# A change to a kernel

A Trainium2 kernel in raw Bass. Each change is traced through the code before it is run; then its result is given, and at the end why.

## The kernel

This version passes the check below. Parts that the changes do not touch are left out, as marked.

~~~python
from contextlib import ExitStack
import numpy as np
import concourse.bass as bass
from concourse import mybir
F32 = mybir.dt.float32
BF16 = mybir.dt.bfloat16
ALU = mybir.AluOpType
ACT = mybir.ActivationFunctionType
AX = mybir.AxisListType
RMAX = bass.bass_isa.ReduceOp.max
C = 128; HW = 28; T = HW * HW; PW = HW + 2; HALF = T // 2; ROWS = HW // 2
TAPS = 9; RING = 4; ROUND = 1.5 * 2.0 ** 23; LEVELS = 15.0
# ... lines 13 to 16 left out
def conv_layers(nc, ai, x1, NP):
    with ExitStack() as ctx:
# ... lines 19 to 49 left out
        def _(sp):
            sp.dma_start(w0[:, :, :], ai["w0t"]).then_inc(s_ld, 16)
            sp.dma_start(w0_rows[:, :], ai["w0r"]).then_inc(s_st, 16)
            sp.dma_start(wq1[:, :, :], ai["w1t"]).then_inc(s_ld, 16)
            sp.dma_start(wq2[:, :, :], ai["w2t"]).then_inc(s_ld, 16)
            for n, k in enumerate(["gamma1", "gamma2", "beta1", "beta2", "mean1", "mean2", "var1", "var2"]):
                sp.dma_start(bn[:, n:n + 1], ai[k].rearrange("(c o) -> c o", o=1)).then_inc(s_ld, 16)
            sp.dma_start(xin[:, :, :], ai["x"][0:1].rearrange("a i c t -> c (a i) t")).then_inc(s_x, 16)
            with sp.Fori(0, NP - 1) as p:
                sp.wait_ge(s_x1, p + 1)
                sp.dma_start(xin[:, :, :], ai["x"][bass.ds(p + 1, 1)].rearrange("a i c t -> c (a i) t")).then_inc(s_x, 16)
                sp.wait_ge(s_o, 4 * p + 4)
                sp.dma_start(x1[bass.ds(p, 1)].rearrange("a i c t -> c (a i) t"), xout[:, :, :]).then_inc(s_st, 16)
            sp.wait_ge(s_o, 4 * NP)
            sp.dma_start(x1[NP - 1:NP].rearrange("a i c t -> c (a i) t"), xout[:, :, :]).then_inc(s_st, 16)
            sp.wait_ge(s_st, 16 * NP + 16)
        @block.gpsimd
        def _(pool):
# ... lines 68 to 75 left out
            pool.affine_select(out=onehot[:, :], in_=onehot[:, :], compare_op=ALU.not_equal, fill=1.0, base=-31, pattern=[[1, 63]], channel_multiplier=0).then_inc(s_pool, 1)
            g3 = group_avg[:, :].rearrange("p (g k) -> p g k", k=4)
            pool.affine_select(out=g3, in_=g3, compare_op=ALU.is_ge, fill=0.0, base=0, pattern=[[-4, 32], [0, 4]], channel_multiplier=1).then_inc(s_pool, 1)
            pool.wait_ge(s_pool, 8)
            pool.affine_select(out=g3, in_=g3, compare_op=ALU.is_ge, fill=0.0, base=3, pattern=[[4, 32], [0, 4]], channel_multiplier=-1).then_inc(s_pool, 1)
# ... lines 81 to 141 left out
        def _(act):
# ... lines 143 to 145 left out
            act.activation(w0_neg[:, :, :], w0[:, :, :], ACT.Copy, scale=-1.0).then_inc(s_wact, 1)
# ... lines 147 to 149 left out
            with act.Fori(0, NP) as p:
# ... lines 151 to 153 left out
                with act.Fori(0, 3) as dy:
                    with act.Fori(0, 3) as dx:
                        j = 9 * p + 3 * dy + dx
                        for r in range(32):
                            act.wait_ge(s_free, j * 32 + r + 1)
                            for g in range(VEC_SHARE[r], 4):
                                act.activation(ring[:, r % RING, g, :].rearrange("c (i h w) -> c i h w", i=2, h=HW), xn[:, :, bass.ds(dy, HW), bass.ds(dx, HW)], ACT.Relu,
                                               bias=w0_neg[:, bass.ds(3 * dy + dx, 1), 4 * r + g]).then_inc(s_ta, 1)
                for c in range(4):
                    act.wait_ge(s_c1, 4 * p + c + 1)
                    act.activation(act1[:, c, :], acc[:, c, 0:HALF], ACT.Relu, scale=bn_q[:, 0:1], bias=bn_shift[:, 0:1]).then_inc(s_a1, 1)
        @block.vector
        def _(dve):
# ... lines 167 to 197 left out
            with dve.Fori(0, NP) as p:
# ... lines 199 to 246 left out
                for c in range(4):
                    im, h = c // 2, c % 2
                    dve.wait_ge(s_c2, 4 * p + c + 1)
                    ins = dve.scalar_tensor_tensor(out=tmp[:, c, :].rearrange("c (h w) -> c h w", w=HW), in0=acc[:, c, 0:HALF].rearrange("c (h w) -> c h w", w=HW), scalar=bn_q[:, 1:2],
# ... lines 251 to 258 left out
                    dve.tensor_scalar(xout[:, im, h * HALF:(h + 1) * HALF], tmp[:, c, :], 1.0 / LEVELS, None, ALU.mult).then_inc(s_o, 1)
# ... lines 260 to 266 left out
NK = 16
SEG = [(196, 392), (98, 196), (49, 98), (0, 49)]
HALVES = [((196, 392), [0]), ((0, 196), [1, 2, 3])]
QUART = HALF // 2
ORDER = [0, 4, 1, 3, 2, 5, 6]
POS = {blk: pos for pos, blk in enumerate(ORDER)}
STEPS = {0: 32, 4: 16, 1: 32, 3: 16, 2: 32, 5: 7}
PER_STEP = {0: 1, 4: 2, 1: 1, 3: 2, 2: 1, 5: 5}
START = {blk: sum(STEPS[o] for o in ORDER[:POS[blk]]) for blk in ORDER}
# ... lines 276 to 283 stand in the diff
    n = 2 if wd > 512 else 1
    return wd, n, wd // n
def buffer_of(blk):
    return 0 if width(blk)[1] == 2 else 1
# ... lines 288 to 294 left out
for _blk, _k in SLOTS:
    SUMS.append((SUMS[-1] if SUMS else 0) + (4 * len(step_rows(_blk, _k)) if _blk < 5 else 1))
LEAD_DVE = RINGS - 1
LEAD_ACT = 3
USES = ["fill2", "fill3", "pt2a", "pt2b", "out2", "fill4", "pt3a", "pt3b", "out3", "fill5", "pt4a", "pt4b", "out4", "pt5a", "pt5b", "out5", "pt6a", "pt6b", "out6",
        "fill0a", "fill0b", "pt0a", "pt0b", "out0", "fill1a", "fill1b", "pt1a", "pt1b", "out1",
        "x0", "x1", "t0", "t1", "w0", "w1"]
# ... lines 302 to 317 stand in the diff
    with ExitStack() as ctx:
        sb = lambda n, s, d=F32: ctx.enter_context(nc.sbuf_tensor("t_" + n, s, d))
# ... lines 320 to 326 stand in the diff
        wa = sb("wa", [128, 128]); rw = sb("rw", [128, 8]); rb = sb("rb", [128, 8]); eb = sb("eb", [8, 128]); lower = sb("lower", [128, 8, 8])
        wqkv = sb("wqkv", [128, 384]); bqk = sb("bqk", [128, 2]); bv = sb("bv", [128, 128])
        ew = sb("ew", [128, 1024]); half7 = sb("half7", [128, NT])
        sg = sb("sg", [128, 16]); lw = sb("lw", [128, 12]); sm8 = sb("sm8", [128, 12]); coef = sb("coef", [128, 4, 16])
        tok2 = sb("tok", [128, 2, NT, 128]); nrm2 = sb("nrm", [128, 2, NT, 128]); tokA = sb("tok_after", [128, NT, 128])
        proj2 = sb("proj", [128, 2, TP]); nrmT = sb("nrmT", [128, TP]); nrmU = sb("nrmU", [128, 2 + 1024])
# ... lines 333 to 335 left out
        ATw = sum(T - 128 * i for i in range(NT)); ATp = ATw + TP - T
        DW = T + TP + NT * 129 + ATp
        side = sb("side", [128, DW])
        def carver(t, size):
            off = [0]
            def carve(shape, parts=128):
                n = int(np.prod(shape)); a = t[0:parts, off[0]:off[0] + n]; off[0] += n
                assert off[0] <= size
                if len(shape) == 1: return a
                names = "abcd"[:len(shape)]
# ... lines 346 to 352 stand in the diff
        carve = carver(side, DW)
        mm_ = carve([NK, 128]); mdif = carve([NK, 128]); mu = carve([3, 128])
        carve = carver(side, DW)
        logit = carve([NT, 8]); prob = carve([NT, 8]); gt = carve([NT, 8, 8]); eq = carve([NT, 8, 8]); gateT = carve([TP], 8)
        carve = carver(side, DW)
        qT = carve([T]); kT = carve([TP]); vaug = carve([NT, 129]); AT = carve([ATp])
        assert NT * 144 + TP <= 2 * T + NT * 129 + TP - T
        zq, zmin = AT[:, 0:T], AT[:, T:2 * T]
        nrmA = AT[:, 0:TP].rearrange("p (t c) -> p t c", c=128)
        ATo = [sum(T - 128 * k for k in range(i)) for i in range(NT)]
        psS = pb("psS", [128, 2, 2, 512]); psF = pb("psF", [128, 512]); psC = pb("psC", [128, 512]); psB = pb("psB", [128, 1024])
        psZ = psS[:, 1, 1, 0:HALF].rearrange("p (a t) -> p a t", a=2)
        class Ev:
            def __init__(self, name, k): self.s = sem(name); self.k = k
# ... lines 367 to 370 left out
        x_in = Ev("x_in", 16)
        lnv = Ev("ln_var", 3); lns = Ev("ln_rstd", 3); lnB = Ev("ln_out", 3); pBT = Ev("ln_turned", 3); eBT = Ev("ln_channels", 3)
        lnv0 = Ev("ln0_var", 1); lns0 = Ev("ln0_rstd", 1); lnB0 = Ev("ln0_out", 1); tok_in = Ev("tokens_ready", 2)
        sums = Ev("sums", SUMS[-1]); th = Ev("tanhs", NS); csum = Ev("corner_sum", 1); cth = Ev("corner_tanh", 1); pK = Ev("corner_scored", 1)
        Sev = Ev("scores_out", 7); mx = Ev("row_max", 7); ex = Ev("exps", 7); eP = Ev("probs", 7)
        pL = Ev("logits", 1); sub8 = Ev("logits_less_max", 1); exp8 = Ev("logits_exp", 1); gate = Ev("gates", 1); pGT = Ev("gates_turned", 1); eGT = Ev("gates_turned_out", 1)
        pEB = Ev("expert_bias", 1); eEB = Ev("expert_bias_added", 1); pY = Ev("expert_out", 14); eY = Ev("expert_added", 14)
        pQ = Ev("qk_made", 2); zm = Ev("qk_min", 2); zexp = Ev("qk_exp", 2); qk = Ev("qk", 2); pV = Ev("v_made", 1); eV = Ev("v", 1)
# ... lines 379 to 385 stand in the diff
            v = ev.k * b + k
            if not isinstance(v, int) or v > 0:
                e.wait_ge(ev.s, v)
        def use(name, b):
            j = USE[name]
            if isinstance(b, int) and b == -1: return j - USE["out1"]
            if isinstance(b, int) and b == NI: return len(USES) * b + j - OLD_USES
            return len(USES) * b + j - (OLD_USES - NEXT_USES)
        def in_step(slot, due, tracks):
            for n, track in enumerate(tracks):
                while due[n] is not None and due[n] <= slot:
                    due[n] = next(track, None)
        def passes(e, prologue, one_pass, last):
            prologue()
            for b in range(3): one_pass(b, b % 2)
            trips = (NI - 4) // 2
# ... lines 402 to 404 left out
            one_pass(NI - 1, 1)
            last()
        no = lambda b, value: isinstance(b, int) and b == value
        def run(tracks, body):
            due = [next(track, None) for track in tracks]
            in_step(-1, due, tracks)
            body(lambda slot: in_step(slot, due, tracks))
            in_step(999, due, tracks)
        def alone(step):
# ... lines 414 to 416 left out
        def _(sp):
            for dst, src in ((wa[:, :], ai["wa"]), (rw[:, :], ai["rw"]), (eb[:, :], ai["eb"]), (wqkv[:, :], ai["wqkv"]), (ew[:, :], ai["ew"]),
                             (rb[:, :], ai["rb"].partition_broadcast(128)), (bv[:, :], ai["bqkv"][256:384].partition_broadcast(128)),
                             (bqk[:, 0:1], ai["bqkv"][0:128].rearrange("(c o) -> c o", o=1)), (bqk[:, 1:2], ai["bqkv"][128:256].rearrange("(c o) -> c o", o=1)),
                             (vcol[:, :], ai["v"].rearrange("(c o) -> c o", o=1)),
                             (sg[:, :], ai["sigma"].partition_broadcast(128)), (lw[:, 0:4], ai["lw"].partition_broadcast(128)), (lw[:, 4:8], ai["gum"].partition_broadcast(128))):
                sp.dma_start(dst, src).then_inc(s_ld, 16)
            def load_x(b, p):
                W(sp, sums, 1, b - 1)
                sp.dma_start(proj2[:, p, 0:T], x1[bass.ds(b, 1)].rearrange("a c t -> c (a t)")).then_inc(x_in.s, 16)
            def mix_setup():
                for i in range(4):
                    if i:
                        sp.wait_ge(s_brf, i)
                    sp.dma_start(mp, ai["mp"][i].rearrange("k d e -> d k e")).then_inc(s_br, 16)
                    sp.dma_start(mm_, ai["mm"][i].rearrange("k d e -> d k e")).then_inc(s_br, 16)
                    sp.dma_start(mu, ai["mu"][i].rearrange("k d e -> d k e")).then_inc(s_br, 16)
                    sp.wait_ge(s_mrun, i + 1)
                    sp.dma_start(mixd[:, :, i, :].rearrange("n d e -> d n e"), mrun.rearrange("p a b c -> p (a b) c")).then_inc(s_mst, 16)
                sp.wait_ge(s_mst, 64)
            def store(d):
# ... lines 438 to 452 stand in the diff
                if not no(b, 0) and not no(b, 1): load_mix(b - 2)
            def prologue():
                sp.wait_ge(s_pc, 10)
                load_x(0, 0)
            def last():
                load_mix(NI - 2)
                load_mix(NI - 1)
                store(NI - 1)
            passes(sp, prologue, one_pass, last)
            W(sp, stored, 0, NI)
        @block.gpsimd
        def _(pool):
            pool.memset(ident[:, :], 0.0).then_inc(s_pc, 1)
# ... lines 466 to 469 left out
            pool.memset(proj2[:, :, T:TP], 0.0).then_inc(s_pc, 1)
            pool.memset(side[:, :], 0.0).then_inc(s_pc, 1)
            pool.memset(S[:, :, T:TP], 0.0).then_inc(s_pc, 1)
            pool.memset(S[:, 6, 768:T], 0.0).then_inc(s_pc, 1)
            pool.memset(nrmU[:, :], 0.0).then_inc(s_pc, 1)
            pool.wait_ge(s_pc, 10)
            pool.affine_select(out=ident[:, :], in_=ident[:, :], compare_op=ALU.not_equal, fill=1.0, base=0, pattern=[[-1, 128]], channel_multiplier=1).then_inc(s_pc, 1)
            pool.affine_select(out=vhot[:, :], in_=vhot[:, :], compare_op=ALU.not_equal, fill=1.0, base=-31, pattern=[[1, 63]], channel_multiplier=0).then_inc(s_pc, 1)
            pool.affine_select(out=causal[:, :], in_=causal[:, :], compare_op=ALU.is_ge, fill=0.0, base=0, pattern=[[1, 128]], channel_multiplier=-1).then_inc(s_pc, 1)
            pool.affine_select(out=lower[:, :, :], in_=lower[:, :, :], compare_op=ALU.is_gt, fill=0.0, base=0, pattern=[[1, 8], [-1, 8]], channel_multiplier=0).then_inc(s_pc, 1)
# ... lines 480 to 483 left out
            def one_pass(b, p, bb=None):
                if not no(b, 0):
                    for k in range(3): root(lnv, lns, k + 1, b - 1)
                if not no(b, NI - 1): root(lnv0, lns0, 1, b + 1)
            def last():
                for k in range(3): root(lnv, lns, k + 1, NI - 1)
            passes(pool, lambda: root(lnv0, lns0, 1, 0), one_pass, last)
        @block.tensor
        def _(pe):
# ... lines 493 to 501 left out
            def next_image(b, p, i):
                tok, nrm, proj = tok2[:, p], nrm2[:, p], proj2[:, p]
# ... lines 504 to 514 left out
                for h in range(2):
                    yield AT_NEXT["w"] + 2 * h
                    bank(f"w{h}", b)
                    pe.matmul(psF[:, 0:HALF], wa[:, :], proj[:, HALF * h:HALF * (h + 1)], start=True, stop=True).then_inc(s_fmade, 1)
            def fill(name, blk, b, ts):
# ... lines 520 to 530 left out
            def soft_old(blk, b, d, nrm):
                at = AT_OLD[blk]
                if blk < 6:
                    yield at["fill"]
                    W(pe, Sev, POS[blk] + 1, d)
                    fill(f"fill{blk}", blk, b, range(blk + 1, NT))
                yield at["pt"]
                W(pe, eP, blk + 1, d)
                turn_probs(f"pt{blk}a", blk, b, range(0, 4))
                yield at["pt"] + 2
                turn_probs(f"pt{blk}b", blk, b, range(4, 7))
                yield at["out"]
                attend(f"out{blk}", blk, b, nrm)
            def soft_new(blk, b, nrm):
                at = AT_NEW[blk]
                yield at["fill"]
                W(pe, Sev, POS[blk] + 1, b)
                fill(f"fill{blk}a", blk, b, range(blk + 1, blk + 5))
                yield at["fill"] + 2
                fill(f"fill{blk}b", blk, b, range(blk + 5, NT))
                yield at["pt"]
                W(pe, eP, blk + 1, b)
                turn_probs(f"pt{blk}a", blk, b, range(0, 4))
                yield at["pt"] + 2
                turn_probs(f"pt{blk}b", blk, b, range(4, 7))
                yield at["out"]
                attend(f"out{blk}", blk, b, nrm)
            def after(d):
                def ln(L):
                    W(pe, lnB, L + 1, d)
                    transposes(lambda t: nrmA[:, t, :], lambda t: psB[:, 128 * t:128 * t + 128], pBT.s)
                yield AT_LN[0] + LN_AT["turn"]
                W(pe, eR, 0, d)
                ln(0)
                yield AT_MOE["logits"]
                W(pe, eBT, 1, d)
                for t in tiles:
                    ins = pe.matmul(psB[:, 8 * t:8 + 8 * t], nrmT[:, 128 * t:128 * t + 128], rw[:, :], start=True, stop=True)
                ins.then_inc(pL.s, 1)
                yield AT_MOE["turn"]
                W(pe, gate, 1, d)
                transposes(lambda t: prob[:, t, :], lambda t: psB[0:8, 128 * t:128 * t + 128], pGT.s)
                yield AT_MOE["bias"]
                W(pe, eGT, 1, d)
                for t in tiles:
# ... lines 576 to 582 stand in the diff
                    pe.matmul(psB[:, 512 * h:512 * h + 512], nrmT[:, 128 * t:128 * t + 128], ew[:, 512 * h:512 * h + 512], start=True, stop=True).then_inc(pY.s, 1)
                yield AT_LN[1] + LN_AT["turn"]
                ln(1)
                for a, at in ((0, AT_LIN["q"]), (1, AT_LIN["k"])):
                    yield at
                    if a == 0: W(pe, eBT, 2, d)
                    else: W(pe, zm, 1, d)
                    for h in range(2):
                        ins = pe.matmul(psB[:, 512 * h:512 * h + HALF], wqkv[:, 128 * a:128 * a + 128], nrmT[:, HALF * h:HALF * (h + 1)], start=True, stop=True)
                    ins.then_inc(pQ.s, 1)
                yield AT_LIN["v"]
                W(pe, zm, 2, d)
                for t in tiles:
                    ins = pe.matmul(psB[:, 128 * t:128 * t + 128], nrmT[:, 128 * t:128 * t + 128], wqkv[:, 256:384], start=True, stop=True)
                ins.then_inc(pV.s, 1)
                for i in tiles:
                    yield AT_LIN["a"] + 2 * i
                    wd = T - 128 * i
                    if i == 0: W(pe, qk, 2, d); W(pe, eV, 1, d)
                    elif i < 4: W(pe, eAT, i, d)
                    else: W(pe, eAT, i - 1, d)
                    o = 0 if wd > 512 else 512 * (i % 2)
                    for c0 in range(0, wd, 512):
                        c1 = min(wd, c0 + 512)
# ... lines 607 to 613 stand in the diff
                        ins = pe.matmul(psB[:, 512 * (t % 2):512 * (t % 2) + 129], AT[:, ATo[i] + 128 * (t - i):ATo[i] + 128 * (t - i) + 128], vaug[:, i, :], start=(i == 0), stop=(i == t))
# ... lines 615 to 629 stand in the diff
                def autoregressive(half):
                    (t0, t1), branches = HALVES[half]
                    W(pe, out_ready, half, d)
                    for j in range(3):
                        for s in branches:
                            lo, hi = SEG[s]
# ... lines 636 to 672 stand in the diff
                    part(*args)
            def one_pass(b, p, bb=None):
                tracks = []
                if not no(b, 0):
# ... lines 677 to 684 stand in the diff
                        if k == 0: W(pe, Sev, (-2, 0)[pos] if pos < 2 else pos - 1, b)
                        wd, nch, w = width(blk)
                        rows = step_rows(blk, k)
                        W(pe, th, st + 1, b)
                        for n, r in enumerate(rows):
                            for h in range(nch):
                                for q in range(4):
                                    g0 = (q * len(rows) + n) * wd if blk == 5 else (4 * n + q) * wd
                                    ins = pe.matmul(psS[32 * q:32 * q + 32, buf, h, 0:w], vhot[:, 31 - r:63 - r], ring[:, st % RINGS, g0 + h * w:g0 + h * w + w],
                                                    start=(r == 0), stop=(r == 31), skip_group_check=True)
                        ins.then_inc(s_credit, 1)
                        step(st)
                    W(pe, cth, 1, b)
                    for r in range(TAIL):
                        ins = pe.matmul(psS[0:32, 1, 0, CORNER_AT:CORNER_AT + TAIL], vhot[:, 31 - r:63 - r], corner[:, TAIL * r:TAIL * (r + 1)], start=(r == 0), stop=(r == TAIL - 1), skip_group_check=True)
# ... lines 700 to 707 stand in the diff
            act.wait_ge(s_set, 2)
            act.activation(sm8[:, 4:8], sm8[:, 0:4], ACT.Exp).then_inc(s_setp, 1)
            act.activation(sg[:, :], sg[:, :], ACT.Sqrt).then_inc(s_setp, 1)
            act.wait_ge(s_setp, 2)
            act.activation(sg[:, :], sg[:, :], ACT.Sqrt).then_inc(s_setp, 1)
            def next_image(b, p):
                proj = proj2[:, p]
                for h, (lo, hi) in enumerate(((0, 512), (512, T))):
                    yield AT_NEXT["tev"] + 2 * h
                    act.wait_ge(s_fmade, use(f"t{h}", b))
                    act.activation(proj[:, lo:hi], psF[:, 0:hi - lo], ACT.Copy).then_inc(s_fread, 1)
                for h in range(2):
                    yield AT_NEXT["wev"] + 2 * h
                    act.wait_ge(s_fmade, use(f"w{h}", b))
                    act.activation(proj[:, HALF * h:HALF * (h + 1)], psF[:, 0:HALF], ACT.Copy).then_inc(s_fread, 1)
            def soft(blk, d, at):
                yield at["exp"]
                R = TOK_ROWS[blk]
                W(act, mx, blk + 1, d)
                act.activation(S[0:R, blk, 0:T], S[0:R, blk, 0:T], ACT.Exp, bias=small[0:R, blk:blk + 1], accum_out=small[0:R, 8 + blk:9 + blk]).then_inc(ex.s, 1)
            def after(d):
                def ln(L):
                    W(act, pBT, L + 1, d)
                    if L < 2: act.activation(nrmT[:, :], psB[:, 0:TP], ACT.Copy).then_inc(eBT.s, 1)
                    else: act.activation(nrmU[:, 2:2 + T], psB[:, 0:T], ACT.Copy).then_inc(eBT.s, 1)
                yield AT_LN[0] + LN_AT["evac"]
                ln(0)
                yield AT_MOE["exp"]
                W(act, sub8, 1, d)
                act.activation(prob[:, :, :], logit[:, :, :], ACT.Exp).then_inc(exp8.s, 1)
                yield AT_MOE["evac"]
                W(act, pGT, 1, d)
                act.activation(gateT[:, :], psB[0:8, 0:TP], ACT.Copy).then_inc(eGT.s, 1)
                yield AT_LN[1] + LN_AT["evac"]
                ln(1)
                for a, at in ((0, AT_LIN["eq"]), (1, AT_LIN["ek"])):
                    yield at
                    W(act, zm, a + 1, d)
# ... lines 746 to 755 stand in the diff
                    act.activation(res, psB[:, 0:T], ACT.Copy).then_inc(eR.s, 1)
                for u in range(4 * NK):
                    at = AT_STU["conv"] + 2 * u + 1
                    if at - 2 < AT_STU["resev"] <= at:
                        yield AT_STU["resev"]
# ... lines 761 to 774 stand in the diff
                        n = 4 * len(step_rows(blk, k)) * width(blk)[0]
                        W(act, sums, SUMS[st], b)
                        act.activation(ring[:, st % RINGS, 0:n], ring[:, st % RINGS, 0:n], ACT.Tanh).then_inc(th.s, 1)
                        step(st - LEAD_ACT)
                    W(act, csum, 1, b)
# ... lines 780 to 786 stand in the diff
        def _(dve):
            class Chain:
                n = 0; turn = None
                def do(self, ins): self.n += 1; ins.then_inc(dch, 1)
                def sync(self): dve.wait_ge(dch, self.n if self.turn is None else token_layers.K * self.turn + self.n)
# ... lines 792 to 842 left out
            def evac(blk, b):
# ... lines 844 to 847 left out
                dve.tensor_copy(S[0:R, blk, 128 * blk:T].rearrange("p (h w) -> p h w", h=nch), psS[0:R, buffer_of(blk), 0:nch, o:o + w]).then_inc(Sev.s, 1)
# ... lines 849 to 855 left out
            def filled(name, blk, b, lo, hi):
                dve.wait_ge(s_fmade, use(name, b))
                dve.tensor_copy(S[:, lo:hi, 128 * blk:128 * blk + 128], psF[:, 0:128 * (hi - lo)].rearrange("p (t c) -> p t c", c=128)).then_inc(s_fread, 1)
            def rowmax(blk, b, d, name):
# ... lines 860 to 862 left out
                dve.tensor_reduce(small[0:R, blk:blk + 1], S[0:R, blk, 0:T], AX.X, ALU.max, negate=True).then_inc(mx.s, 1)
            def scale(blk, d):
# ... lines 865 to 867 left out
                dve.tensor_scalar(S[0:R, blk, 0:T], S[0:R, blk, 0:T], small[0:R, 16 + blk:17 + blk], None, ALU.mult).then_inc(eP.s, 1)
            def turned(name, blk, b, lo, hi):
                R = TOK_ROWS[blk]
                dve.wait_ge(s_fmade, use(name, b))
                dve.tensor_copy(PT[:, lo:hi, 0:R], psF[:, 0:128 * (hi - lo)].rearrange("p (t c) -> p t c", c=128)[:, :, 0:R]).then_inc(s_fread, 1)
            def add_attended(name, blk, b, tok):
                R = TOK_ROWS[blk]
                dve.wait_ge(s_fmade, use(name, b))
                dve.tensor_tensor(tok[0:R, blk, :], tok[0:R, blk, :], psF[0:R, 0:128], ALU.add).then_inc(s_fread, 1)
            def soft_old(blk, b, d, tok):
                at = AT_OLD[blk]
                if blk < 6:
                    yield at["rowmax"]
                    filled(f"fill{blk}", blk, b, blk + 1, NT)
                    rowmax(blk, b, d, f"fill{blk}")
                    if blk == 5: rowmax(6, b, d, "fill5")
                    yield at["scale"]
                    scale(blk, d)
                    if blk == 5: scale(6, d)
                yield at["pt"] + 1
                turned(f"pt{blk}a", blk, b, 0, 4)
                yield at["pt"] + 3
                turned(f"pt{blk}b", blk, b, 4, 7)
                yield at["out"] + 1
                add_attended(f"out{blk}", blk, b, tok)
# ... lines 893 to 907 left out
            def ln(at, tok, nrm, d, k, evs, free):
# ... lines 909 to 925 left out
            def next_image(b, p, i):
                tok, nrm = tok2[:, p], nrm2[:, p]
                yield AT_NEXT["tok"]
                dve.wait_ge(s_fmade, use("x0", b))
                dve.tensor_copy(tok[:, 0:4, :], psF[:, 0:512].rearrange("p (t c) -> p t c", c=128)).then_inc(s_fread, 1)
                yield AT_NEXT["tok"] + 2
                dve.wait_ge(s_fmade, use("x1", b))
                dve.tensor_copy(tok[:, 4:7, :], psF[:, 0:384].rearrange("p (t c) -> p t c", c=128)).then_inc(s_fread, 1)
# ... lines 934 to 937 left out
            def after(d, b, p):
                tok = tok2[:, p]
# ... lines 940 to 943 left out
                yield from ln(AT_LN[0], tok, nrmA, d, 1, (lnv, lns, lnB), attention_added)
                yield AT_MOE["bias_add"]
                W(dve, pL, 1, d)
                pl = psB[:, 0:56].rearrange("p (t e) -> p t e", e=8)
# ... lines 948 to 951 left out
                yield AT_MOE["rank"]
# ... lines 953 to 958 left out
                yield AT_MOE["rank2"]
                c.link(dve.tensor_tensor(eq[:, :, :, :], other, mine, ALU.is_equal))
                c.link(dve.tensor_tensor(eq[:, :, :, :], eq[:, :, :, :], lower[:, :, :].unsqueeze(1).to_broadcast([128, NT, 8, 8]), ALU.mult))
                c.link(dve.tensor_tensor(gt[:, :, :, :], gt[:, :, :, :], eq[:, :, :, :], ALU.add))
                yield AT_MOE["gate"]
# ... lines 964 to 968 left out
                dve.tensor_tensor(prob[:, :, :], prob[:, :, :], bc(small[:, 40:47]), ALU.mult).then_inc(gate.s, 1)
                yield AT_MOE["bias_used"]
                W(dve, pEB, 1, d)
                W(dve, pR, 0, d)
                dve.tensor_tensor(tokA[:, :, :], tok[:, :, :], psB[:, 0:TP].rearrange("p (t c) -> p t c", c=128), ALU.add).then_inc(eEB.s, 1)
# ... lines 974 to 980 stand in the diff
                    if i: W(dve, eY, i, d)
                    for e in range(4):
                        ins = dve.scalar_tensor_tensor(out=tokA[0:R, t, :], in0=psB[0:R, 512 * h + 128 * e:512 * h + 128 * e + 128], scalar=prob[0:R, t, 4 * h + e:4 * h + e + 1], in1=tokA[0:R, t, :], op0=ALU.mult, op1=ALU.add)
                        if e < 3: c.link(ins)
# ... lines 985 to 988 left out
                yield from ln(AT_LN[1], tokA, nrmA, d, 2, (lnv, lns, lnB), experts_added)
                v2 = lambda x: x.rearrange("p (h w) -> p h w", h=2)
                for a, at_z, at_out in ((0, AT_LIN["zq"], AT_LIN["qout"]), (1, AT_LIN["zk"], AT_LIN["kout"])):
                    yield at_z
                    W(dve, pQ, a + 1, d)
                    c.link(dve.tensor_scalar(v2(zq), psB[:, :].rearrange("p (h w) -> p h w", h=2)[:, :, 0:HALF], bqk[:, a:a + 1], None, ALU.add))
                    dve.tensor_scalar(zmin, zq, 0.0, None, ALU.min).then_inc(zm.s, 1)
                    yield at_out
                    W(dve, zexp, a + 1, d)
                    dve.scalar_tensor_tensor(out=(qT, kT[:, 0:T])[a], in0=zq, scalar=0.0, in1=zmin, op0=ALU.max, op1=ALU.add).then_inc(qk.s, 1)
                    W(dve, qk, a + 1, d)
                yield AT_LIN["vout"]
                W(dve, pV, 1, d)
                c.do(dve.tensor_tensor(vaug[:, :, 0:128], psB[:, 0:TP].rearrange("p (t c) -> p t c", c=128), bv[:, :].unsqueeze(1).to_broadcast([128, NT, 128]), ALU.add))
                c.sync()
                dve.memset(vaug[:, :, 128:129], 1.0).then_inc(eV.s, 1)
                for i in tiles:
                    yield AT_LIN["a"] + 2 * i + 1
                    wd = T - 128 * i; R = TOK_ROWS[i]
                    W(dve, pAT, i + 1, d)
                    o = 0 if wd > 512 else 512 * (i % 2)
                    ins = dve.tensor_tensor(AT[:, ATo[i]:ATo[i] + R], psB[:, o:o + R], causal[:, 0:R], ALU.mult)
                    if wd > R:
                        c.link(ins)
# ... lines 1013 to 1019 stand in the diff
                    c.link(dve.reciprocal(small[0:R, 48 + t:49 + t], small[0:R, 48 + t:49 + t]))
                    dve.scalar_tensor_tensor(out=tokA[0:R, t, :], in0=psB[0:R, o:o + 128], scalar=small[0:R, 48 + t:49 + t], in1=tokA[0:R, t, :], op0=ALU.mult, op1=ALU.add).then_inc(eN.s, 1)
                def linear_added():
                    W(dve, eN, 7, d)
                    c.do(dve.memset(pad[:, 3:4], 0.0))
                yield from ln(AT_LN[2], tokA, nrmA, d, 3, (lnv, lns, lnB), linear_added)
            def spectral_out(d, half):
                yield AT_STU["out"][half]
                t0, t1 = HALVES[half][0]
                W(dve, eR, 1, d)
                W(dve, pZ, 2 * NK * (half + 1), d)
                r2 = res[:, 2 * t0:2 * t1].rearrange("p (t a) -> p a t", a=2)
                dve.tensor_tensor(r2, r2, psZ, ALU.add).then_inc(out_ready.s, 1)
            seen = {}
            def one_pass(b, p, bb=None):
                if bb is not None and c.turn is None: c.turn = bb; seen["at"] = c.n
                if bb is None and c.turn is not None:
                    K = c.n - seen["at"]
                    assert K == token_layers.K, K
                    c.turn = None; c.n = seen["at"] + K * ((NI - 4) // 2)
                proj = proj2[:, p]
                tracks = [evacs(b)]
                if not no(b, 0):
                    tracks += [last_evacs(b - 1)] + [soft_old(blk, b, b - 1, tok2[:, 1 - p]) for blk in range(2, 7)]
                tracks += [soft_new(blk, b, tok2[:, p]) for blk in range(2)]
                if not no(b, NI - 1): tracks.append(next_image(b, 1 - p, b + 1))
                if not no(b, 0): tracks.append(after(b - 1, b, 1 - p))
                if not no(b, 0) and not no(b, 1):
                    if not no(b, 2): tracks.append(spectral_out(b - 3, 1))
                    tracks.append(spectral_out(b - 2, 0))
                if no(b, 0): tracks.append(mix_setup())
                def body(step):
                    dve.wait_ge(s_fread, use("w1", b - 1))
                    for st, (blk, k) in enumerate(SLOTS):
                        rows = step_rows(blk, k); wd = T - 128 * blk
                        v = NS * b + st + 1 - RINGS
                        if not isinstance(v, int) or v > 0: dve.wait_ge(s_credit, v)
                        if blk < 5:
                            for n, r in enumerate(rows):
                                for q in range(4):
                                    i = 128 * blk + 32 * q + r; g = 4 * n + q
                                    dve.tensor_scalar(ring[:, st % RINGS, g * wd:(g + 1) * wd], proj[:, 128 * blk:T], proj[:, i:i + 1], None, ALU.add).then_inc(sums.s, 1)
# ... lines 1062 to 1085 left out
def kernel(**inputs):
# ... lines 1087 to 1094 left out
    toep = phi.reshape(32, 128 + HALF)[:, 127 - _np.arange(128)[:, None] + _np.arange(HALF + 1)[None, :]].transpose(1, 0, 2)
# ... lines 1096 to 1118 left out
~~~

## The check

Each version is built for the chip and then run in the instruction-level simulator with its race detector on. The run must end, and the outputs must be finite and agree with the reference within bounds. A version can fail by a data race, a semaphore race, a deadlock, NaN or inf, wrong values, a read of memory that it has not written, or a refusal by the build. The simulator fills memory that was never written with NaN and refuses most reads of bytes that still belong to an earlier tile. The race detector takes semaphore waits and drains, with what follows from them, as order. Queue order serves between TensorE's matmuls and transposes, except in the row-tile case below; on another engine it does not order a compute instruction's write after an earlier compute instruction's read, whatever the distance. It also counts as data races, when nothing orders them, two engines on one PSUM bank and 32-partition quadrant, reads included; two matmuls from different row tiles of one tiling mode into one bank and quadrant; and two Pool instructions in which different Q7 cores both read or both write the same 16 partitions, the cores being counted from each operand's start partition. A wait on an engine's compute instruction covers its earlier compute instructions. Most reads of SBUF or PSUM bytes last written under another tensor's name are refused, padding included.

## Change 1, to the kernel above

~~~diff
--- before.py
+++ after.py
@@ -276,8 +276,8 @@
 NS = START[6]
 CORNER_AT = 480
 MIXES = 4
-FILTS = 4
-UTS = 3
+FILTS = 3
+UTS = 4
 LN_EPS = 1e-5
 def width(blk):
     wd = T - 128 * blk
@@ -302,16 +302,15 @@
 USE = {name: j + 1 for j, name in enumerate(USES)}
 OLD_USES = USE["out6"]; NEXT_USES = 6
 AT_EVAC = 1
-AT_OLD = {2: dict(fill=0, rowmax=1, exp=2, scale=3, pt=4, out=8), 3: dict(fill=2, rowmax=3, exp=4, scale=5, pt=12, out=16),
-          4: dict(fill=10, rowmax=11, exp=12, scale=13, pt=20, out=24), 5: dict(fill=18, rowmax=19, exp=20, scale=21, pt=26, out=30), 6: dict(pt=32, out=36)}
-AT_NEW = {0: dict(fill=38, rowmax=41, exp=42, scale=43, pt=44, out=48), 1: dict(fill=82, rowmax=85, exp=86, scale=87, pt=88, out=92)}
+AT_OLD = {2: dict(fill=1, rowmax=2, exp=3, scale=4, pt=5, out=9), 3: dict(fill=3, rowmax=4, exp=5, scale=6, pt=13, out=17),
+          4: dict(fill=11, rowmax=12, exp=13, scale=14, pt=21, out=25), 5: dict(fill=19, rowmax=20, exp=21, scale=22, pt=27, out=31), 6: dict(pt=33, out=37)}
+AT_NEW = {0: dict(fill=39, rowmax=42, exp=43, scale=44, pt=45, out=49), 1: dict(fill=83, rowmax=86, exp=87, scale=88, pt=89, out=93)}
 LN_AT = dict(stats=0, aggr=1, norm=3, turn=4, evac=5)
-AT_LN = [38, 71, 107]
-AT_MOE = dict(logits=44, bias_add=45, exp=46, rank=47, rank2=48, gate=49, turn=50, evac=51, bias=52, bias_used=53, y=54)
-AT_LIN = dict(q=77, zq=78, eq=79, qout=80, k=79, zk=80, ek=81, kout=82, v=81, vout=82, a=83, n=98)
-AT_STU = dict(u=0, uev=1, res=14, resev=16, conv=3, ar=[5, 71], out=[70, 1])
-MIX_LAG = 4
-AT_NEXT = dict(x=98, tok=99, ln=113, t=117, tev=118, w=121, wev=122)
+AT_LN = [39, 69, 105]
+AT_MOE = dict(logits=45, bias_add=46, exp=47, rank=48, rank2=49, gate=50, turn=51, evac=52, bias=53, bias_used=54, y=55)
+AT_LIN = dict(q=77, zq=78, eq=79, qout=80, k=79, zk=80, ek=81, kout=82, v=81, vout=82, a=83, n=97)
+AT_STU = dict(u=124, uev=126, res=15, resev=16, conv=1, mix=7, ar=[5, 71], out=[70, 1])
+AT_NEXT = dict(x=99, tok=100, ln=111, t=115, tev=116, w=119, wev=120)
 AT_MIX = [2, 34, 66, 98]
 def token_layers(nc, ai, x1, out_dram, NI):
     mixd = nc.dram_tensor("mix_scratch", (2 * NK, 128, 4, 128), F32, kind="Internal").ap()
@@ -320,7 +319,7 @@
         pb = lambda n, s, d=F32: ctx.enter_context(nc.psum_tensor("t_" + n, s, d))
         sem = lambda n: ctx.enter_context(nc.semaphore("t_" + n))
         TW = HALF + 1
-        WORK = FILTS * TW + MIXES * 512 + 1024 + UTS * HALF + T
+        WORK = FILTS * 2 * TW + MIXES * 512 + 2048 + UTS * HALF + T
         work = sb("filter_work", [128, WORK])
         mixu = sb("mixu", [128, 4, 3, 128])
         ident = sb("ident", [128, 128]); causal = sb("causal", [128, 128]); vhot = sb("vhot", [128, 63]); vcol = sb("vcol", [128, 1])
@@ -346,7 +345,7 @@
                 return a.rearrange(f"p ({' '.join(names)}) -> p {' '.join(names)}", **{c: s for c, s in zip(names, shape)})
             return carve
         carve = carver(work, WORK)
-        toep = carve([FILTS, TW]); mixr = carve([MIXES, 4, 128]); U = carve([2, 4, 128]); UT = carve([UTS, HALF]); res = carve([T])
+        toep = carve([FILTS, 2, TW]); mixr = carve([MIXES, 4, 128]); U2 = carve([2, 2, 4, 128]); UT = carve([UTS, HALF]); res = carve([T])
         carve = carver(work, WORK)
         mp = carve([NK, 128]); mrun = carve([NK, 2, 128])
         msum = mp
@@ -379,7 +378,7 @@
         pAT = Ev("pairs", 7); eAT = Ev("pairs_out", 7); pN = Ev("lin_out", 7); eN = Ev("lin_added", 7)
         pU = Ev("times_turned", 2); eU = Ev("times", 1); pR = Ev("rest_turned", 1); eR = Ev("rest", 1); pC = Ev("filtered", 64); eC = Ev("filtered_out", 64); pZ = Ev("mixed", 64)
         out_ready = Ev("out_ready", 2); stored = Ev("stored", 16)
-        filt_in = [Ev(f"filter_in{i}", 16 * 4 * NK // FILTS) for i in range(FILTS)]
+        filt_in = Ev("filters_in", 16 * 2 * NK)
         mix_in = [Ev(f"mix_in{i}", 16 * 4 * NK // MIXES) for i in range(MIXES)]
         block = ctx.enter_context(nc.Block())
         def W(e, ev, k, b):
@@ -438,15 +437,20 @@
                 W(sp, out_ready, 2, d)
                 sp.dma_start(out_dram[bass.ds(d, 1)].rearrange("a c t -> c (a t)"), res).then_inc(stored.s, 16)
             def load_mix(d):
-                for u in range(4 * NK):
-                    half, n = divmod(u, 2 * NK)
+                def filters(j):
+                    half, n = divmod(2 * j, 2 * NK)
+                    cols = HALVES[half][0][1] + 1
+                    W(sp, pC, 2 * (j - FILTS) + 2, d)
+                    if j: W(sp, filt_in, 16 * j, d)
+                    sp.dma_start(toep[:, j % FILTS, :, 0:cols], ai["toep"][:, n:n + 2, 0:cols]).then_inc(filt_in.s, 16)
+                filters(0)
+                for m in range(4 * NK):
+                    half, n = divmod(m, 2 * NK)
                     m0, m1 = HALVES[half][1][0], HALVES[half][1][-1] + 1
-                    W(sp, pC, u - FILTS + 1, d)
-                    cols = HALVES[half][0][1] + 1
-                    sp.dma_start(toep[:, u % FILTS, 0:cols], ai["toep"][:, n, 0:cols]).then_inc(filt_in[u % FILTS].s, 16)
-                    W(sp, pZ, u - MIXES + 1, d)
-                    sp.dma_start(mixr[:, u % MIXES, m0:m1, :], mixd[n, :, m0:m1, :]).then_inc(mix_in[u % MIXES].s, 16)
-                    if u == MIXES - 1 and not no(d, 0): store(d - 1)
+                    if m % 2 == 0 and m + 2 < 4 * NK: filters(m // 2 + 1)
+                    W(sp, pZ, m - MIXES + 1, d)
+                    sp.dma_start(mixr[:, m % MIXES, m0:m1, :], mixd[n, :, m0:m1, :]).then_inc(mix_in[m % MIXES].s, 16)
+                    if m == MIXES - 1 and not no(d, 0): store(d - 1)
             def one_pass(b, p, bb=None):
                 if not no(b, NI - 1): load_x(b + 1, 1 - p)
                 if no(b, 0): mix_setup()
@@ -576,7 +580,7 @@
                     ins = pe.matmul(psB[:, 128 * t:128 * t + 128], gateT[:, 128 * t:128 * t + 128], eb[:, :], start=True, stop=True)
                 ins.then_inc(pEB.s, 1)
                 for i in range(14):
-                    yield AT_MOE["y"] + i
+                    yield AT_MOE["y"] + i // 2 * 2
                     t, h = i // 2, i % 2
                     if i < 2: W(pe, eEB, 1, d)
                     else: W(pe, eY, i - 1, d)
@@ -607,7 +611,7 @@
                         ins = pe.matmul(psB[:, o + c0:o + c1], kT[:, 128 * i:128 * i + 128], qT[:, 128 * i + c0:128 * i + c1], start=True, stop=True)
                     ins.then_inc(pAT.s, 1)
                 for t in tiles:
-                    yield AT_LIN["n"] + t
+                    yield AT_LIN["n"] + t // 2 * 2
                     if t == 0: W(pe, eAT, 7, d)
                     if t >= 2: W(pe, eN, t - 1, d)
                     for i in range(t + 1):
@@ -615,15 +619,17 @@
                     ins.then_inc(pN.s, 1)
                 yield AT_LN[2] + LN_AT["turn"]
                 ln(2)
-            def spectral(d):
+            def turn_u(d):
+                yield AT_STU["u"]
+                W(pe, eBT, 3, d)
+                for par in range(2):
+                    for i in range(4):
+                        c0 = 2 + par + 256 * i
+                        ins = pe.transpose(psB[:, 512 * par + 128 * i:512 * par + 128 * i + 128], nrmU[:, c0:c0 + 255:2], ident[:, :])
+                    ins.then_inc(pU.s, 1)
+            def spectral(d, p):
+                U = U2[:, p]
                 sums2 = lambda lo, hi, t0: psZ[:, :, lo - t0:hi - t0]
-                def turn_u():
-                    W(pe, eBT, 3, d)
-                    for par in range(2):
-                        for i in range(4):
-                            c0 = 2 + par + 256 * i
-                            ins = pe.transpose(psB[:, 512 * par + 128 * i:512 * par + 128 * i + 128], nrmU[:, c0:c0 + 255:2], ident[:, :])
-                        ins.then_inc(pU.s, 1)
                 def turn_res():
                     W(pe, eU, 1, d)
                     transposes(lambda t: tokA[:, t, :], lambda t: psB[:, 128 * t:128 * t + 128], pR.s)
@@ -636,37 +642,35 @@
                             c0 = 2 - j + 2 * lo
                             pe.matmul(sums2(lo, hi, t0), mixu[:, s, j, :], nrmU[:, c0:c0 + 2 * (hi - lo)].rearrange("p (t a) -> p a t", a=2), start=(j == 0 and s == branches[0]), stop=False, skip_group_check=True)
                 def conv(u):
-                    half, n = divmod(u, 2 * NK)
+                    j, par = divmod(u, 2)
+                    half, n = divmod(2 * j, 2 * NK)
                     (t0, t1), _ = HALVES[half]
-                    W(pe, filt_in[u % FILTS], 16 * (u // FILTS + 1), d)
+                    if par == 0: W(pe, filt_in, 16 * (j + 1), d)
                     W(pe, eC, u, d)
+                    out = psC[:, 0:HALF].rearrange("p (f t) -> p f t", f=2)
                     tiles_in = [i for i in range(4) if 128 * i < t1]
-                    for par in range(2):
-                        src = par if n < NK else 1 - par
-                        shift = 1 if (n >= NK and par == 0) else 0
-                        for i in tiles_in:
-                            c0 = max(t0, 128 * i)
-                            o = QUART * par - t0
-                            ins = pe.matmul(psC[:, o + c0:o + t1], U[:, src, i, :], toep[:, u % FILTS, 1 - shift + c0 - 128 * i:1 - shift + t1 - 128 * i],
-                                            start=(par == 0 and i == 0), stop=(par == 1 and i == tiles_in[-1]), skip_group_check=True)
+                    src = par if n < NK else 1 - par
+                    shift = 1 if (n >= NK and par == 0) else 0
+                    for i in tiles_in:
+                        c0 = max(t0, 128 * i)
+                        ins = pe.matmul(out[:, :, c0 - t0:t1 - t0], U[:, src, i, :], toep[:, j % FILTS, :, 1 - shift + c0 - 128 * i:1 - shift + t1 - 128 * i],
+                                        start=(i == 0), stop=(i == tiles_in[-1]), skip_group_check=True)
                     ins.then_inc(pC.s, 1)
-                def mixin(u):
-                    half, n = divmod(u, 2 * NK)
+                def mixin(m):
+                    j, f = divmod(m, 2)
+                    half, n = divmod(m, 2 * NK)
                     (t0, t1), branches = HALVES[half]
-                    W(pe, mix_in[u % MIXES], 16 * (u // MIXES + 1), d)
-                    W(pe, eC, u + 1, d)
+                    W(pe, mix_in[m % MIXES], 16 * (m // MIXES + 1), d)
+                    W(pe, eC, 2 * j + 2, d)
                     for s in branches:
                         lo, hi = SEG[s]
-                        ins = pe.matmul(sums2(lo, hi, t0), mixr[:, u % MIXES, s, :], UT[:, u % UTS, :].rearrange("p (a t) -> p a t", a=2)[:, :, lo - t0:hi - t0],
+                        ins = pe.matmul(sums2(lo, hi, t0), mixr[:, m % MIXES, s, :], UT[:, 2 * j % UTS:2 * j % UTS + 2, QUART * f + lo - t0:QUART * f + hi - t0],
                                         start=False, stop=(n == 2 * NK - 1), skip_group_check=True)
                     ins.then_inc(pZ.s, 1)
-                yield AT_STU["u"]
-                turn_u()
                 todo = [(AT_STU["res"], 0, turn_res, ())]
                 todo += [(AT_STU["ar"][half], 1, autoregressive, (half,)) for half in range(2)]
                 for u in range(4 * NK):
-                    at = AT_STU["conv"] + 2 * u
-                    todo += [(at, 3, conv, (u,)), (at + MIX_LAG, 2, mixin, (u,))]
+                    todo += [(AT_STU["conv"] + 2 * u, 3, conv, (u,)), (AT_STU["mix"] + 2 * u, 2, mixin, (u,))]
                 for at, _, part, args in sorted(todo, key=lambda x: x[:2]):
                     yield at
                     if part is conv and args == (0,): W(pe, eU, 1, d)
@@ -677,8 +681,8 @@
                     tracks += [soft_old(blk, b, b - 1, nrm2[:, 1 - p]) for blk in range(2, 7)]
                 tracks += [soft_new(blk, b, nrm2[:, p]) for blk in range(2)]
                 if not no(b, NI - 1): tracks.append(next_image(b, 1 - p, b + 1))
-                if not no(b, 0): tracks.append(after(b - 1))
-                if not no(b, 0) and not no(b, 1): tracks.append(spectral(b - 2))
+                if not no(b, 0): tracks += [after(b - 1), turn_u(b - 1)]
+                if not no(b, 0) and not no(b, 1): tracks.append(spectral(b - 2, p))
                 def body(step):
                     for st, (blk, k) in enumerate(SLOTS):
                         buf = buffer_of(blk); pos = POS[blk]
@@ -700,8 +704,8 @@
                     ins.then_inc(pK.s, 1)
                 run(tracks, body)
             def last():
-                run([soft_old(blk, NI, NI - 1, nrm2[:, 1]) for blk in range(2, 7)] + [after(NI - 1), spectral(NI - 2)], alone)
-                run([spectral(NI - 1)], alone)
+                run([soft_old(blk, NI, NI - 1, nrm2[:, 1]) for blk in range(2, 7)] + [after(NI - 1), turn_u(NI - 1), spectral(NI - 2, 0)], alone)
+                run([spectral(NI - 1, 1)], alone)
             passes(pe, lambda: run([next_image(-1, 0, 0)], alone), one_pass, last)
         @block.scalar
         def _(act):
@@ -746,10 +750,11 @@
                     act.activation(zmin, zmin, ACT.Exp).then_inc(zexp.s, 1)
                 yield AT_LN[2] + LN_AT["evac"]
                 ln(2)
-            def spectral(d):
+            def turn_u(d, p):
                 yield AT_STU["uev"]
                 W(act, pU, 2, d)
-                act.activation(U[:, :, :, :], psB[:, :].rearrange("p (a b c) -> p a b c", a=2, b=4), ACT.Copy).then_inc(eU.s, 1)
+                act.activation(U2[:, p], psB[:, :].rearrange("p (a b c) -> p a b c", a=2, b=4), ACT.Copy).then_inc(eU.s, 1)
+            def spectral(d):
                 def residual():
                     W(act, pR, 1, d)
                     W(act, stored, 0, d)
@@ -761,14 +766,14 @@
                         residual()
                     yield at
                     W(act, pC, u + 1, d)
-                    W(act, pZ, u - UTS + 1, d)
+                    W(act, pZ, u // 2 * 2 - 2, d)
                     act.activation(UT[:, u % UTS, :], psC[:, 0:HALF], ACT.Copy).then_inc(eC.s, 1)
             def one_pass(b, p, bb=None):
                 tracks = []
                 if not no(b, 0): tracks += [soft(blk, b - 1, dict(AT_OLD[blk], exp=AT_OLD[min(blk, 5)]["exp"])) for blk in range(2, 7)]
                 tracks += [soft(blk, b, AT_NEW[blk]) for blk in range(2)]
                 if not no(b, NI - 1): tracks.append(next_image(b, 1 - p))
-                if not no(b, 0): tracks.append(after(b - 1))
+                if not no(b, 0): tracks += [after(b - 1), turn_u(b - 1, 1 - p)]
                 if not no(b, 0) and not no(b, 1): tracks.append(spectral(b - 2))
                 def body(step):
                     for st, (blk, k) in enumerate(SLOTS):
@@ -780,7 +785,7 @@
                     act.activation(corner[:, :], corner[:, :], ACT.Tanh).then_inc(cth.s, 1)
                 run(tracks, body)
             def last():
-                run([soft(blk, NI - 1, dict(AT_OLD[blk], exp=AT_OLD[min(blk, 5)]["exp"])) for blk in range(2, 7)] + [after(NI - 1), spectral(NI - 2)], alone)
+                run([soft(blk, NI - 1, dict(AT_OLD[blk], exp=AT_OLD[min(blk, 5)]["exp"])) for blk in range(2, 7)] + [after(NI - 1), turn_u(NI - 1, 1), spectral(NI - 2)], alone)
                 run([spectral(NI - 1)], alone)
             passes(act, lambda: run([next_image(-1, 0)], alone), one_pass, last)
         @block.vector
@@ -974,7 +979,7 @@
                 W(dve, gate, 1, d)
                 W(dve, eEB, 1, d)
                 for i in range(14):
-                    yield AT_MOE["y"] + i + 1
+                    yield AT_MOE["y"] + i // 2 * 2 + 1
                     t, h = i // 2, i % 2
                     R = TOK_ROWS[t]
                     W(dve, pY, i + 1, d)
@@ -1013,7 +1018,7 @@
                         ins = dve.tensor_copy(AT[:, ATo[i] + R:ATo[i] + wd], psB[:, o + R:o + wd])
                     ins.then_inc(eAT.s, 1)
                 for t in tiles:
-                    yield AT_LIN["n"] + t + 1
+                    yield AT_LIN["n"] + t // 2 * 2 + 1
                     R = TOK_ROWS[t]; o = 512 * (t % 2)
                     W(dve, pN, t + 1, d)
                     c.link(dve.tensor_scalar(small[0:R, 48 + t:49 + t], psB[0:R, o + 128:o + 129], 1e-6, None, ALU.add))
~~~

### Trace

1. Hunks in order.
   - Constants: `FILTS` 4→3, `UTS` 3→4.
   - Slot tables: `AT_OLD`, `AT_NEW`, `AT_LN`, `AT_STU` and others shift; `mix=7` replaces `MIX_LAG`.
   - `WORK`, `toep` and `U2`: `toep` slots hold two filters; `U` becomes two parities.
   - `filt_in`: one event of 512 per image instead of four.
   - `load_mix`: filters are loaded in pairs, 32 loads per image.
   - PE expert and `lin` loops: two items per slot.
   - PE `turn_u`: moves one pass earlier. `conv(u)` covers two filters for one parity (`psC`, `pC`); `mixin(m)` reads two `UT` slots.
   - ACT: `turn_u` writes `U2[:, p]`; the `UT` wait becomes `pZ` at `u // 2 * 2 - 2`.
   - DVE: expert and `lin` slots follow the PE.

2. Carving. `toep` takes 3·2·393, `mixr` 4·512, `U2` 2·2·512 = 2048, `UT` 4·392 and `res` 784, which is exactly `WORK`. Growth is 786 + 1024 + 392 = 2202 floats, 8808 bytes per partition. The other allocations are partly left out, so no total can be formed.

3. `conv` shapes. Half 0: t0=196, t1=392, tiles 0..3. Tile 0 has c0=196 and writes `out[:, :, 0:196]` for both filters with start, so all 392 columns begin there; later tiles cover suffixes. The toep slice ends at most at 393, and `cols` is 393. Half 1 uses tiles 0 and 1, and `cols` is 197. 392 fp32 columns fit one bank. A pair n, n+1 with n even never straddles `NK` = 16, so one `src` and `shift` serve both. The operands are legal.

4. `UT`. ACT at u=4 writes slot 0 after `pZ` 2, so mixins 0 and 1, readers of slots 0 and 1, are done. u=5 has the same wait. Across images 64 % 4 = 0; u=0 also waits `pC` 1 of the new image, and conv 0 is issued after mixin 63 on PE. The Trainium skill says matmuls complete in program order. No conflict here.

5. Can conv, ACT and mixin block each other? Mixin m at slot 7+2m needs `eC` 2j+2, from conv 2j+1 at slot 4j+3, issued earlier. ACT u=4 needs mixin 1 at slot 9; conv 5, which waits for ACT u=4, sits at slot 11. SP's filters(m/2+1) waits `pC` m-2, earlier than mixin m. No cycle appears.

6. `U2`. Pass b: `turn_u(b-1, 1-p)` writes half 1-p at slots 124/126 while `spectral(b-2, p)` reads half p. The next pass reads what was written, with conv 0 waiting `eU` 1. At the end `U2[:, 1]` is written for NI-1 and read by `spectral(NI-1, 1)`. `nrmU` is rewritten by ln(2), whose evacuation waits on PE transposes issued after `autoregressive(1)` at slot 71. `psB` is handed on by `turn_res` waiting `eU`, and `ln(0)` waiting `eR`. These hold.

7. `filt_in`. Load j first waits `16*j` of image d, so each load is issued only after the previous one has landed and one semaphore counts unambiguously. conv waits 16·(j+1). For d → d+1 the base is 512·d = 16·32·d, consistent.

8. Reuse of `toep` slots inside an image. Load j waits `pC` 2(j-3)+2. For j=3 that is 2: convs 0 and 1, which read slot 0, are done. j=31 waits 58: convs 56 and 57 (j=28, slot 1) are done. Correct.

9. Reuse across images: does the count still name the right occupant? 32 % 3 = 2, so slots restart out of phase. At the end of image d-1, j=29 is in slot 2, j=30 in slot 0, j=31 in slot 1. Load j=0 of image d waits 64d-4, that is convs through u=59, but slot 0 is read by u=60 and 61. Load j=1 waits 64d-2, through u=61, but slot 1 is read by u=62 and 63. Load j=2 waits 64d, which is sufficient.

10. Does some other SP wait close these? The last `mixr` load of image d-1 (m=63) waits `pZ` 60, so mixin 59 is done. Mixin 59 is at slot 7+118=125, conv 61 at 123. Sorted by slot and then priority, conv 61 precedes mixin 59, while conv 62 at slot 125 has priority 3 and follows it, and conv 63 comes at 127. So load j=0 is covered for u=60 and 61. Load j=1 runs at m=0 before that iteration's `pZ` wait, having passed only 64d-2 and `filt_in` 16. Convs 62 and 63 are not covered by either.

11. `load_x(b + 1, 1 - p)` precedes `load_mix(b - 2)` in most passes and waits for the first `sums` of pass b. That DVE work waits `s_credit` for a PE step `RINGS` back, which may lie after conv 63 at slot 127; `RINGS` is not printed. So ordinary passes may be covered.

12. In pass NI-1, however, `if not no(b, NI - 1): load_x(...)` skips that wait, and `load_mix(NI-3)` follows `load_mix(NI-4)` with nothing between. `last()` likewise calls `load_mix(NI - 2)` and `load_mix(NI - 1)` back to back. `store(d - 1)`, which waits `out_ready`, comes only at m=3, after filters(1). So the DMA of filters(1) into `toep[:, 1]` has no order after convs 62 and 63 of the previous image, which read `toep[:, 1]`. The old code had 64 % 4 = 0, so its count named the true occupant.

13. Does the load of j=0 order them? It waits only for a DMA that itself was issued after `pZ` 60. Nothing later from PE enters. The write-after-read stays unordered even if timing happens to let conv 63 go first, and if it does not, conv 62 or 63 reads the next image's filter.

14. Paired slots for experts and `lin`: PE i=2 at slot 57 waits `eY` 1 from DVE at slot 56; PE t=2 at 99 waits `eN` 1 from 98. The semaphore guards are unchanged. The `psF` order keeps out6 (37), fill0 (39), out1 (93), x0 (99).

15. Weighing. The one fault found is the three-slot ring restarting at 0 after 32 loads, with waits that assume the ring continues. It exists on every schedule as an unordered SP DMA write against PE reads in the last images, so a data race is the forecast, with wrong values only a possible consequence.

Verdict before the run: it fails with a data race (chance of passing: 6 in 100).

### Result

The version failed with a semaphore race.

~~~text
SemaphoreRace: SP (I-3570) increments semaphore 190:t_filters_in from 6656 to 6672 and is not ordered after PE (I-15125)'s wait for it >= 6656, which can be met by SP (I-3552) (incremented it to 6656) and also by this update: on hardware the wait may pass after either.
~~~

## Trying a fix

Both SP lines are filter loads of `filters(j)`. Since `filt_in` counts 512 per image, 6656 = 512·12 + 16·32: SP I-3552 is load j=31 of image 12, PE I-15125 is the wait of its conv 62, and SP I-3570 is load j=0 of image 13. The new single semaphore relies on `if j: W(sp, filt_in, 16 * j, d)`, which j=0 skips. Its `pC` wait, 64·13-4, stops at conv 59, and the `pZ` 60 of step 10 reaches only conv 61. So I-3570 follows neither that wait nor the counted landing. A repair must order the restart after conv 62. Clamping the `pC` offset at zero does so for j=0 and also protects slot 1 for j=1, the uncovered reuse of step 9; a `filt_in` wait alone would not.

~~~diff
--- before.py
+++ after.py
@@ -441,5 +441,5 @@
                     half, n = divmod(2 * j, 2 * NK)
                     cols = HALVES[half][0][1] + 1
-                    W(sp, pC, 2 * (j - FILTS) + 2, d)
+                    W(sp, pC, max(0, 2 * (j - FILTS) + 2), d)
                     if j: W(sp, filt_in, 16 * j, d)
                     sp.dma_start(toep[:, j % FILTS, :, 0:cols], ai["toep"][:, n:n + 2, 0:cols]).then_inc(filt_in.s, 16)
~~~

Loads 0 and 1 now wait for `pC` 64d, so all filter reads and `filt_in` waits of the previous image precede them; j=2 already did. From j=3 the counts stay as they were. Those convs need only loads already issued and no store of their own image, so no deadlock cycle appears. Space and totals are unchanged. The main risk is a hidden fault around the earlier `turn_u`, where `U2` overlays setup memory, or in left-out lines. Chance of passing: 87 in 100.

The patched version passed the check.

The run confirms that the clamped `pC` count removes the reported race and lets the check end; slot 1 was not tested alone, and the patched version was not run on a chip. The patch cures the fault. It gives up prefetching loads 0 and 1 under the last convs. One `W(sp, pC, 0, d)` before `filters(0)` would also serve. "A repair must order the restart after conv 62" is too strict for the reported race: a wait of load j=0 for `filt_in` 512d, the landing of load j=31, would clear it too. The reuse of slot 1 is what needs convs 62 and 63 done. "need only loads already issued" is false: ACT's `residual()` also waits for `stored`, whose store is issued by then.

## Why change 1 failed

An increment that a wait did not count is safe when it is ordered after the wait, or after the increments that the wait counted. The message shows the first half of the rule, and load j=0 met neither half. The DMA page of the Trainium skill gives the harm: when DMAs share a semaphore, early increments of the later one can fill the count while the earlier data is stale. A chip could be harmed (not run).

Before the change, each of the four slots had its own semaphore, and a slot's next load waited on `pC` for the conv that had already waited on it.

The trace in hindsight. Step 7 is false: "Load j first waits `16*j` of image d, so each load is issued only after the previous one has landed and one semaphore counts unambiguously." The printed `if j:` exempts j=0, and the step checked only the base 512·d at the image boundary.

Step 10 came within a line of it. It showed that conv 62 follows the last `pZ` order SP had passed, and used this only for the bytes of `toep`. Step 13's "It waits only for a DMA that itself was issued after `pZ` 60" holds of load j=1, whose `filt_in` 16 names load j=0; load j=0 itself has no wait on `filt_in`.

The `toep` race of steps 9 to 13 holds by the code, but no message shows it. It comes one load after j=0, so the semaphore race is met first. In the patched version both loads wait for 64d, which closes it although 32 % 3 is still 2.

Earlier images were likely ordered by `load_x`, as step 11 supposed; `NI` and `RINGS` are not printed.

To carry over. When per-slot DMA semaphores are merged into one, check that every load, the first of each outer trip included, is ordered after the previous load's full count or its consumer's wait. When the ring size changes, check that it still divides the loads per trip, or that the wait of each first load covers the last reader of its slot in the previous trip.
